# A change to a kernel

A Trainium2 kernel in Tile. Each change is traced through the code before it is run; then its result is given, and at the end why.

## The reference

~~~python
import numpy as np
import jax
import jax.numpy as jnp
def _softmax(x, axis=-1):
    return jax.nn.softmax(x, axis=axis)
def _gelu(x):
    return jax.nn.gelu(x, approximate=True)
def _silu(x):
    return jax.nn.silu(x)
def _sigmoid(x):
    return jax.nn.sigmoid(x)
def _layernorm(x, axis=-1, eps=1e-05):
    m = jnp.mean(x, axis=axis, keepdims=True)
    v = jnp.var(x, axis=axis, keepdims=True)
    return (x - m) / jnp.sqrt(v + eps)
def _scatter_add(tgt, idx, src, axis=0):
    return tgt.at[idx].add(src)
def _segment_sum(src, seg, n):
    return jax.ops.segment_sum(src, seg, n)
kernel_name = 'mk_adaln_ffn_d1_seqx_r4_4a0a41'
def setup_inputs(seed: int=0):
    np.random.seed(seed)
    _w = jnp.asarray
    def _rec_inputs():
        import jax
        import jax.numpy as jnp
        _rk = jax.random.key(seed)
        x = -7.109e-05 + 0.9999 * jax.random.normal(jax.random.fold_in(_rk, 1), (2, 1024, 256), jnp.float32)
        _lenS = 1024 - jax.random.randint(jax.random.fold_in(_rk, 7), (2,), 0, max(1, 1024 // 4) + 1, jnp.int32)
        _lenS2 = 1024 - jax.random.randint(jax.random.fold_in(_rk, 8), (2,), 0, max(1, 1024 // 4) + 1, jnp.int32)
        cond_1024 = 0.00191187 + 0.999416 * jax.random.normal(jax.random.fold_in(_rk, 11), (2, 256), jnp.float32)
        return (x, cond_1024)
    x, cond_1024 = _rec_inputs()
    def _L0_cond_setup():
        import jax, jax.numpy as jnp
        import numpy as np
        N, T, D, H = (64, 64, 256, 256)
        key = jax.random.key(seed)
        k1, k2, k3, k4 = jax.random.split(key, 4)
        x = jax.random.normal(k1, (N, T, D), dtype=jnp.float32)
        h0 = jax.random.normal(k2, (N, H), dtype=jnp.float32)
        Wx = jax.random.normal(k3, (D, H), dtype=jnp.float32) / jnp.sqrt(jnp.float32(D))
        Wh = jax.random.normal(k4, (H, H), dtype=jnp.float32) / jnp.sqrt(jnp.float32(H))
        b = jnp.zeros((H,), dtype=jnp.float32)
        return {'x': x, 'h0': h0, 'Wx': Wx, 'Wh': Wh, 'b': b}
    _L0_cond_all = _L0_cond_setup()
    _L0_cond_in = {k: v for k, v in _L0_cond_all.items() if k in ('Wx', 'Wh', 'b')}
    del _L0_cond_all
    def _L0_ffn_setup():
        import jax, jax.numpy as jnp
        import numpy as np
        B, S, H = (2, 512, 256)
        E, I, K = (8, 1024, 2)
        def _moe_forward(x, gate_w, wg, wu, wd):
            b, s, h = x.shape
            x_flat = x.reshape(-1, h)
            logits = x_flat @ gate_w.T
            top_v, top_i = jax.lax.top_k(logits, K)
            probs = jax.nn.softmax(top_v.astype(jnp.float32), axis=-1).astype(logits.dtype)
            one_hot = jax.nn.one_hot(top_i, E, dtype=probs.dtype)
            combine = jnp.einsum('tk,tke->et', probs, one_hot)
            def body(acc, ws):
                wge, wue, wde, we = ws
                hidden = jax.nn.silu(x_flat @ wge.T) * (x_flat @ wue.T)
                return (acc + we[:, None] * (hidden @ wde.T), None)
            out, _ = jax.lax.scan(body, jnp.zeros_like(x_flat), (wg, wu, wd, combine))
            return out.reshape(b, s, h)
        key = jax.random.key(seed)
        ks = jax.random.split(key, 5)
        scale_h = 1.0 / np.sqrt(H)
        scale_i = 1.0 / np.sqrt(I)
        x = jax.random.normal(ks[0], (B, S, H), dtype=jnp.float32)
        gate_w = jax.random.normal(ks[1], (E, H), dtype=jnp.float32) * scale_h
        wg = jax.random.normal(ks[2], (E, I, H), dtype=jnp.float32) * scale_h
        wu = jax.random.normal(ks[3], (E, I, H), dtype=jnp.float32) * scale_h
        wd = jax.random.normal(ks[4], (E, H, I), dtype=jnp.float32) * scale_i
        return {'x': x, 'gate_w': gate_w, 'wg': wg, 'wu': wu, 'wd': wd}
    _L0_ffn_all = _L0_ffn_setup()
    _L0_ffn_in = {k: v for k, v in _L0_ffn_all.items() if k in ('gate_w', 'wg', 'wu', 'wd')}
    del _L0_ffn_all
    return {'x': x, 'cond_1024': cond_1024, 'L0_cond_Wx': _L0_cond_in['Wx'], 'L0_cond_Wh': _L0_cond_in['Wh'], 'L0_cond_b': _L0_cond_in['b'], 'L0_ffn_gate_w': _L0_ffn_in['gate_w'], 'L0_ffn_wg': _L0_ffn_in['wg'], 'L0_ffn_wu': _L0_ffn_in['wu'], 'L0_ffn_wd': _L0_ffn_in['wd']}
def reference(x, cond_1024, L0_cond_Wx, L0_cond_Wh, L0_cond_b, L0_ffn_gate_w, L0_ffn_wg, L0_ffn_wu, L0_ffn_wd):
    import jax
    import jax.numpy as jnp
    def _L0_cond_ref(x, h0, Wx, Wh, b):
        import jax, jax.numpy as jnp
        import numpy as np
        N, T, D, H = (64, 64, 256, 256)
        xW = jnp.einsum('ntd,dh->nth', x, Wx) + b
        def step(prev_h, xw_t):
            next_h = jnp.tanh(xw_t + prev_h @ Wh)
            return (next_h, next_h)
        _, hs = jax.lax.scan(step, h0, jnp.swapaxes(xW, 0, 1))
        return jnp.swapaxes(hs, 0, 1)
    def _L0_ffn_ref(x, gate_w, wg, wu, wd):
        import jax, jax.numpy as jnp
        import numpy as np
        B, S, H = (2, 512, 256)
        E, I, K = (8, 1024, 2)
        def _moe_forward(x, gate_w, wg, wu, wd):
            b, s, h = x.shape
            x_flat = x.reshape(-1, h)
            logits = x_flat @ gate_w.T
            top_v, top_i = jax.lax.top_k(logits, K)
            probs = jax.nn.softmax(top_v.astype(jnp.float32), axis=-1).astype(logits.dtype)
            one_hot = jax.nn.one_hot(top_i, E, dtype=probs.dtype)
            combine = jnp.einsum('tk,tke->et', probs, one_hot)
            def body(acc, ws):
                wge, wue, wde, we = ws
                hidden = jax.nn.silu(x_flat @ wge.T) * (x_flat @ wue.T)
                return (acc + we[:, None] * (hidden @ wde.T), None)
            out, _ = jax.lax.scan(body, jnp.zeros_like(x_flat), (wg, wu, wd, combine))
            return out.reshape(b, s, h)
        return _moe_forward(x, gate_w, wg, wu, wd)
    x = x + _L0_ffn_ref(_L0_cond_ref(x, cond_1024, L0_cond_Wx, L0_cond_Wh, L0_cond_b), L0_ffn_gate_w, L0_ffn_wg, L0_ffn_wu, L0_ffn_wd)
    return x
_drawn_inputs = setup_inputs
def setup_inputs(seed=0):
    import zlib
    import numpy as np
    out = dict(_drawn_inputs(seed))
    spreads = {'L0_cond_b': (0.0, 0.1)}
    factors = {}
    for name, (base, spread) in spreads.items():
        noise = np.random.default_rng([zlib.crc32(name.encode()), seed]).standard_normal(out[name].shape)
        drawn = base * np.exp(spread * noise) if base else spread * noise
        out[name] = jnp.asarray(drawn.astype(out[name].dtype))
    for name, factor in factors.items():
        out[name] = (out[name] * factor).astype(out[name].dtype)
    return out
~~~

## The kernel

This version passes the check below. Parts that the changes do not touch are left out, as marked.

~~~python
import bisect
import heapq
from contextlib import ExitStack
import concourse.bass as bass
import concourse.tile as tile
from concourse import mybir
from concourse._compat import with_exitstack
F32 = mybir.dt.float32
F16 = mybir.dt.float16
I32 = mybir.dt.int32
U32 = mybir.dt.uint32
AF = mybir.ActivationFunctionType
ALU = mybir.AluOpType
AX = mybir.AxisListType
PSUM = bass.MemoryType.PSUM
DRAM = bass.MemoryType.DRAM
T, NB, D, E, I = 1024, 2, 256, 8, 1024
NTOK = T * NB
BLK = 128
CAP = NTOK
LROWS = E * CAP + BLK
PAD0 = NTOK
HROW = 256
REC = 8 + 12288
PIECES = [(0, 8 + 2048)] + [(8 + 2048 * j, 8 + 2048 * (j + 1)) for j in (1, 2, 3)] + [(8 + 8192 + 2048 * j, 8 + 8192 + 2048 * (j + 1)) for j in (0, 1)]
NWB = 5
EXP23 = float(1 << 23)
ROUNDS = [30] + [22] * 45 + [4]
FIRST_BLOCK_ROUND = 11
AHEAD = 0
FIRST = 16
KICK = 340
HALVES = 4
PRE = 1
def worst_pending(rounds, cap=BLK, n=E):
    s = [0] * (n + 1)
    def tidy(v):
        for k in range(2, n + 1):
            v[k] = min(v[k], int(v[k - 1] * k / (k - 1)))
        for k in range(n - 1, 0, -1):
            v[k] = min(v[k], v[k + 1])
    for f, nb in rounds:
        s = [0] + [s[k] + (f // 2 if k == 1 else f) for k in range(1, n + 1)]
        tidy(s)
        for _ in range(nb):
            m = [0] * (n + 1)
            for k in range(1, n + 1):
                a = s[k + 1] * k / (k + 1) if k < n else s[n] * (n - 1) / n
                m[k] = int(max(a, s[k] - cap, 0))
            s = m
            tidy(s)
    return s
def block_plan():
    per_round = [1 if FIRST_BLOCK_ROUND <= r < len(ROUNDS) - 1 else 0 for r in range(len(ROUNDS))]
    per_round[FIRST_BLOCK_ROUND] += AHEAD
    per_round[-2] += PRE
    s = worst_pending([(2 * NB * n, b) for n, b in zip(ROUNDS[:-1], per_round)])
    return per_round, [s[k] // k + NB * ROUNDS[-1] for k in range(1, E + 1)]
LAT = {"PE": 230, "ACT": 200, "DVE": 180, "POOL": 250, "SP": 100}
SELF = {"PE": 0, "ACT": 140, "DVE": 130, "POOL": 150, "SP": 0}
EDGE, EDGE_B = 700.0, 300.0
COLD, WARM = 750.0, 744.0
SLOT = 239.0
PAUSE = 7000.0
SLACK = 3000.0
BIG = 200000
QUEUED = 1500.0
RES = {
# ... lines 69 to 72 left out
class Task:
    __slots__ = ("eng", "dur", "fn", "preds", "succs", "prio", "ready", "start", "left", "dma", "fixed", "seq", "after")
class Plan:
    def __init__(self):
        self.tasks = []
        self.writer = {}
        self.readers = {}
    def add(self, eng, dur, fn, r=(), w=(), prio=9, dma=0, fixed=None, after=None):
        t = Task()
        t.eng, t.dur, t.fn, t.prio, t.dma, t.fixed, t.after = eng, dur, fn, prio, dma, fixed, after
        t.preds, t.succs, t.ready, t.start = {}, [], 0.0, None
        t.seq = len(self.tasks)
        for x in r:
            if x in self.writer:
                t.preds[self.writer[x].seq] = self.writer[x]
        for x in w:
            if x in self.writer:
                t.preds[self.writer[x].seq] = self.writer[x]
            for q in self.readers.get(x, ()):
                t.preds[q.seq] = q
        t.preds.pop(t.seq, None)
        for x in r:
            self.readers.setdefault(x, []).append(t)
        for x in w:
            self.writer[x] = t
            self.readers[x] = []
        self.tasks.append(t)
        return t
    def schedule(self, nsteps, kick=None, pauses=()):
        base = [0.0]
# ... lines 103 to 129 left out
        hw_free = [0.0]
        late = 0.0
        self.lates = []
        def free_end(t):
            return t.start + (t.dur * 1.92 if t.eng == "PE" and t.fixed is None and t.start < warm else t.dur)
        def edge(t, q):
            if (t.fixed is not None and q.fixed is not None) or t.start >= base[-1]:
                return 0.0
            return EDGE_B if t.prio >= 10 else EDGE
        def finish(t):
            nonlocal late
            if t.fixed is not None:
                late = max(late, t.ready - t.start)
                self.lates.append((t.ready - t.start, t))
            if t.dma:
                at = t.start + t.dur
                if t.eng == "SP":
                    at = hw_free[0] = max(hw_free[0] + 25.0, at) + 450.0
                dma_free[0] = max(at + 650.0, dma_free[0]) + 20.0 + t.dma / 360.0
                done = dma_free[0] + 950.0 + SLACK
            for q in t.succs:
                if t.dma:
                    at = done
                elif q.eng == t.eng:
                    at = free_end(t) + SELF[t.eng]
                else:
                    at = free_end(t) + LAT[t.eng] + edge(t, q)
                q.ready = max(q.ready, at)
                q.left -= 1
                if q.left == 0:
                    put(q)
        fixedq = []
        def put(q):
            if q.fixed is not None:
                heapq.heappush(fixedq, (base[q.fixed[0]] + q.fixed[1], q.seq, q))
            else:
                avail[q.eng].append(q)
        for t in self.tasks:
            t.left = len(t.preds)
# ... lines 169 to 173 left out
        done = 0
# ... lines 175 to 197 left out
        self.late = late
        self.end = max(t.start for t in self.tasks)
        return sorted(self.tasks, key=lambda t: (t.start, t.seq))
@with_exitstack
def rnn_moe_kernel(ctx: ExitStack, tc: tile.TileContext, xk, xtb, h0k, wx, wh, bias, gateT, wcat, out):
    nc = tc.nc
    ctx.enter_context(tc.manual_schedule(engines=None))
    cp = ctx.enter_context(tc.tile_pool(name="const", bufs=1))
    pp = ctx.enter_context(tc.tile_pool(name="psum", bufs=1, space=PSUM))
    dp = ctx.enter_context(tc.tile_pool(name="dram", bufs=1, space=DRAM))
    def sb(name, shape, dt=F32):
        return cp.tile([128] + list(shape), dt, name=name)
    def ps(name):
        return pp.tile([128, 512], F32, name=name)
    rec = dp.tile([E, 128, REC // 2], I32, name="rec")
    Ld = dp.tile([LROWS, 2], I32, name="Ld")
    Hd = dp.tile([NTOK + BLK, HROW], I32, name="Hd")
    XB = [ps(f"xb{i}") for i in range(3)]
    GU = [ps(f"gu{i}") for i in range(2)]
    YB, MR, MB = ps("yb"), ps("mr"), ps("mb")
    Wi = [sb(f"w{i}", [REC // 2], I32) for i in range(NWB)]
    W = [q.bitcast(F16) for q in Wi]
# ... lines 220 to 229 left out
    XQ = [(0, 1024), (1024, 2048), (2048, 3072), (3072, 3584), (3584, 4096)]
    def load_x(c0, c1):
        par, k, i0 = c0 // 2048, c0 // 1024 % 2, c0 % 1024
        nc.sync.dma_start(xall[:, c0:c1], xk[par, :, k].rearrange("p s b -> p (s b)")[:, i0 : i0 + c1 - c0])
# ... lines 234 to 257 left out
    def pow2(name, sq, n):
        a = sb(name + "_sq", [n])
        qi = sb(name + "_qi", [n], I32)
        q = sb(name + "_q", [n])
        return a, qi, q
    def scale_bits(o, q, mul, add):
        nc.vector.tensor_scalar(o, q, mul * EXP23, add * EXP23, ALU.mult, ALU.add)
    pid = sb("pid", [1])
# ... lines 266 to 268 left out
    iota8 = sb("iota8", [8])
    nc.vector.tensor_copy(iota8, iota8i)
    tie = sb("tie", [8])
# ... lines 272 to 278 left out
    padrow = sb("padrow", [1])
# ... lines 280 to 286 left out
    tailb = sb("tailb", [8])
    nc.vector.tensor_scalar(tailb, iota8, float(CAP), None, ALU.mult)
    headb = sb("headb", [8])
# ... lines 290 to 293 left out
    ttr = nc.vector.tensor_tensor_reduce
    def squares(e, src, col):
        w = src.shape[-1]
        if e == 0:
            nc.scalar.activation(junk32[0 : src.shape[0], 0:w], src, AF.Square, accum_out=acc[0 : src.shape[0], col : col + 1])
        else:
            ttr(junk32[0 : src.shape[0], 512 : 512 + w], src, src, 1.0, 0.0, ALU.mult, ALU.add, accum_out=acc[0 : src.shape[0], col : col + 1])
    squares(0, flat(wx32), 2)
    for q, (c0, c1) in enumerate(XQ):
# ... lines 303 to 330 left out
    zreg = nc.scalar.alloc_register("zscale")
    def split_x(f, src, c0, c1):
        d1, d2, sr = x1[f][:, :, c0:c1], x2[f][:, :, c0:c1], src[:, :, c0:c1]
        return (
            lambda: nc.scalar.activation(d1, sr, AF.Copy, scale=sx),
            lambda: nc.vector.scalar_tensor_tensor(d2, sr, sx, d1, ALU.mult, ALU.subtract),
        )
# ... lines 338 to 369 left out
    add = plan.add
# ... lines 371 to 378 left out
    def step_bank(t):
        f, s = bank_of[t]
        bank, res = (GU[t % 2], f"G{t % 2}") if t < 2 * FIRST else (XB[fbank[f]], f"xb{fbank[f]}")
        return bank.rearrange("p (m s b) -> p m s b", m=2, b=2)[:, :, s, :], res
    def fill_mm(xb, f, m, i, c0, c1, first):
        def go():
            lo, hi = m * 256 + c0, m * 256 + c1
# ... lines 386 to 393 left out
        return go
    def fill(f, t=0, done=0):
        par, s0, n = fills[f]
        fb = fbank[f]
        cuts = [done, 64, 128]
        cuts = [c for c in cuts if c <= n]
        gap = (2 * s0 - t - 8) / (14.0 * (len(cuts) - 1)) if s0 else 1.0
        if done:
            src, sr = xall5[:, par], [f"W2_{'d' if p >= 8 else 'g'}{p}{x}" for p in range(12) for x in ("", "l")] + ["W2_s"]
        else:
            src, sr = xs[f % 2], [f"xs{f % 2}"]
            add("SP", 60, lambda: nc.sync.dma_start(src[:, :, 0:n, :], xk[par, :, :, s0 : s0 + n, :]), w=sr, prio=0, dma=n * 2048)
        for c0, c1 in zip(cuts, cuts[1:]):
            fns = split_x(fb, src, c0, c1)
            add("ACT", 410, fns[0], r=sr, w=[f"x1{fb}_{c0 // 64}"], prio=0)
            add("DVE", 400, fns[1], r=sr + [f"x1{fb}_{c0 // 64}"], w=[f"x2{fb}_{c0 // 64}"], prio=0)
        i = 0
        for c0, c1 in zip(cuts, cuts[1:]):
            for m in range(2):
                for j in range(7):
                    rd = [f"x{2 if j > 4 else 1}{fb}_{c0 // 64}"] if j else []
                    add("PE", 56, fill_mm(XB[fb], f, m, j, 2 * c0, 2 * c1, i == 0), r=rd, w=[f"xb{fb}"], prio=0, after=t + int(i * gap))
                    i += 1
    def h0_mm(m, k):
        nc.tensor.matmul(step_bank(0)[0][:, m, :], whs[:, k, m * 128 : (m + 1) * 128], h032[:, k, :], start=m == 0 and k == 0, stop=False, skip_group_check=True)
# ... lines 419 to 425 left out
    hist = [(cp.tile([128, 2, n, 2], F16, name=f"h1_{r}"), cp.tile([128, 2, n, 2], F16, name=f"h2_{r}")) for r, n in enumerate(ROUNDS)]
# ... lines 427 to 431 left out
        def mms(part):
            if t == 0:
                return
            rp, jp = step_round[t - 1]
            a1, b1 = hist[rp]
            pairs = ((w1, a1), (w2, a1)) if part == 0 else ((w1, b1),)
            mm = [(wt, hv, jp, m, k) for wt, hv in pairs for m in range(2) for k in range(2)]
            for wt, hv, jp, m, k in mm:
                nc.tensor.matmul(z[:, m, :], wt[:, k, m * 128 : (m + 1) * 128], hv[:, k, jp, :], start=False, stop=True, skip_group_check=True)
# ... lines 441 to 445 left out
        add("DVE", 75, lambda: nc.vector.tensor_tensor(h2n, z, h1n, ALU.subtract), r=[f"z{t}", f"h1_{t}", xb], w=[f"h{t}"], fixed=(t + 1, 17.0))
# ... lines 447 to 452 left out
    def stage(e):
        return Wi[3 + e % 2].bitcast(F32)
    def prep(e):
        st, wb, p2 = stage(e), W[e % 3], e % 2
        sres, wres = f"W{3 + p2}", f"W{e % 3}"
        A = lambda n: f"{n}{p2}"
        for c in range(3):
            add("SP", 60, lambda c=c: nc.sync.dma_start(st[:, c * 2048 : (c + 1) * 2048], wcat[e, :, c * 2048 : (c + 1) * 2048]), w=[f"{sres}_{c}"], prio=3, dma=1 << 20)
        for p in range(12):
            src = st[:, p * 512 : (p + 1) * 512]
            res = f"{sres}_{p // 4}"
            if p % 3 == 0:
                add("DVE", 610, lambda src=src, p=p: nc.vector.tensor_tensor_reduce(junk[:, 0], src, src, 1.0, 0.0, ALU.mult, ALU.add, accum_out=qacc[:, p2, p : p + 1]), r=[res], w=[A("qacc") + f"_{p}", "junk0"], prio=3)
            else:
                add("ACT", 560, lambda src=src, p=p: nc.scalar.activation(junk[:, 1], src, AF.Square, accum_out=qacc[:, p2, p : p + 1]), r=[res], w=[A("qacc") + f"_{p}", "junk1"], prio=3)
        add("DVE", 90, lambda: nc.vector.tensor_reduce(q3[:, p2], qacc[:, p2].rearrange("p (a b) -> p a b", a=3), AX.X, ALU.add), r=[A("qacc") + f"_{p}" for p in range(12)], w=[A("q3")], prio=3)
        add("PE", 60, lambda: nc.tensor.matmul(MB[:, 0:3], onesf[:, 0:128], q3[:, p2], start=True, stop=True), r=[A("q3")], w=["MB"], prio=3)
        add("DVE", 80, lambda: nc.vector.tensor_copy(qe["a"][:, p2], MB[:, 0:3]), r=["MB"], w=[A("qea")], prio=3)
        add("DVE", 80, lambda: nc.vector.tensor_single_scalar(qe["i"][:, p2], qe["a"][:, p2].bitcast(I32), 24, ALU.logical_shift_right), r=[A("qea")], w=[A("qei")], prio=3)
        add("DVE", 80, lambda: nc.vector.tensor_copy(qe["f"][:, p2], qe["i"][:, p2]), r=[A("qei")], w=[A("qef")], prio=3)
        add("DVE", 80, lambda: scale_bits(qe["s"][:, p2], qe["f"][:, p2], -1.0, 204.0), r=[A("qef")], w=[A("qes")], prio=3)
        qf, qq = qe["f"], qo
        add("DVE", 80, lambda: scale_bits(qo[:, p2, 0:1], qf[:, p2, 0:1], 1.0, 50.0), r=[A("qef")], w=[A("qo0")], prio=3)
        add("DVE", 80, lambda: scale_bits(qo[:, p2, 1:2], qf[:, p2, 0:1], -1.0, 192.0), r=[A("qef")], w=[A("qo1")], prio=3)
        add("DVE", 80, lambda: nc.vector.tensor_reduce(qt[:, p2, 0:1], qf[:, p2], AX.X, ALU.add), r=[A("qef")], w=[A("qt0")], prio=3)
        for c, off in ((1, -81.0), (2, -92.0)):
            add("DVE", 80, lambda c=c, off=off: nc.vector.tensor_scalar(qt[:, p2, c : c + 1], qt[:, p2, 0:1], off, 1.0, ALU.add, ALU.max), r=[A("qt0")], w=[A(f"qt{c}")], prio=3)
            add("DVE", 80, lambda c=c: nc.vector.tensor_scalar(qo[:, p2, c + 1 : c + 2], qt[:, p2, c : c + 1], 254.0, EXP23, ALU.min, ALU.mult), r=[A(f"qt{c}")], w=[A(f"qo{c + 1}")], prio=3)
        add("DVE", 80, lambda: nc.vector.tensor_copy(Wi[e % 3][:, 0:4], qo[:, p2]), r=[A(f"qo{c}") for c in range(4)], w=[wres + "_s"], prio=3)
        for p in range(12):
            src = st[:, p * 512 : (p + 1) * 512]
            sc = qe["s"][:, p2, p // 4 : p // 4 + 1].bitcast(F32)
            if p < 8:
                gv = wb[:, 8:8200].rearrange("p (j t k h c) -> p t k h j c", j=4, t=2, k=2, h=2)
                ty, k, j0 = p // 4, (p % 4) // 2, (p % 2) * 2
                hi, lo = gv[:, ty, k, 0, j0 : j0 + 2, :], gv[:, ty, k, 1, j0 : j0 + 2, :]
            else:
                dv = wb[:, 8200:REC].rearrange("p (i h c) -> p i h c", h=2, c=256)
                i0 = (p - 8) * 2
                hi, lo = dv[:, i0 : i0 + 2, 0, :], dv[:, i0 : i0 + 2, 1, :]
            s_in = src.rearrange("p (i c) -> p i c", i=2)
            res, part = f"{sres}_{p // 4}", wres + ("_d" if p >= 8 else "_g")
            if p % 2:
                add("DVE", 340, lambda hi=hi, s_in=s_in, sc=sc: nc.vector.tensor_scalar(hi, s_in, sc, None, ALU.mult), r=[res, A("qes")], w=[f"{part}{p}"], prio=3)
            else:
                add("ACT", 560, lambda hi=hi, s_in=s_in, sc=sc: nc.scalar.activation(hi, s_in, AF.Copy, scale=sc), r=[res, A("qes")], w=[f"{part}{p}"], prio=3)
            add("DVE", 610, lambda hi=hi, lo=lo, s_in=s_in, sc=sc: nc.vector.scalar_tensor_tensor(lo, s_in, sc, hi, ALU.mult, ALU.subtract), r=[res, f"{part}{p}", A("qes")], w=[f"{part}{p}l"], prio=3)
        allr = [f"{wres}_{'d' if p >= 8 else 'g'}{p}{x}" for p in range(12) for x in ("", "l")] + [wres + "_s"]
        add("SP", 60, lambda: nc.sync.dma_start(rec[e], Wi[e % 3]), r=allr, w=[f"rec{e}"], prio=3, dma=REC * 256)
        for x in allr:
            plan.readers.setdefault(x, [])
    NR = 5
# ... lines 505 to 511 left out
    def routing(r):
        R = ROUNDS[r]
        n = NB * R
        m = 2 * n
        t0 = sum(ROUNDS[:r])
        v = r % NR
        B = rb[v]
        X = lambda s: f"{s}_r{v}"
        h1, h2 = hist[r]
        hk = lambda h, k: h[:, k].rearrange("p s b -> p (s b)")
        hd = B["hd"].rearrange("p (h c) -> p h c", h=2)[:, :, 0 : 2 * m].rearrange("p h (k c) -> p h k c", k=2)
        steps = [f"h{t}" for t in range(t0, t0 + R)]
        MRT = MR.bitcast(F16)
        PR = 1
        TT, TS = nc.vector.tensor_tensor, nc.vector.tensor_scalar
        for i in range(2):
            src = (h1, h2)[i].rearrange("p k s b -> p k (s b)").unsqueeze(2).to_broadcast([128, 2, 2, n])
            add("ACT", 270, lambda i=i, src=src: nc.scalar.copy(hd[:, i].rearrange("p k (d c) -> p k d c", d=2), src), r=steps, w=[X(f"hd{i}")], prio=PR)
        def logits():
            ops = [(0, g1), (0, g2), (1, g1)]
            for i, (hh, gg) in enumerate(ops):
                for k in range(2):
                    nc.tensor.matmul(MR[:m, 256:264], hd[:, hh, k], gg[:, k], start=i == 0 and k == 0, stop=i == 2 and k == 1, skip_group_check=True)
        add("PE", 170, logits, r=[X("hd0"), X("hd1"), "gate"], w=["MR"], prio=PR)
        for q in range(4):
            add("PE", 58, lambda q=q: nc.tensor.transpose(MRT[:n, q * 128 : (q + 1) * 128], hk((h1, h2)[q // 2], q % 2), ident), r=steps, w=["MR"], prio=PR)
        add("DVE", 80, lambda: nc.vector.tensor_copy(B["lg"][:m], MR[:m, 256:264]), r=["MR"], w=[X("lg")], prio=PR)
        add("ACT", 490, lambda: nc.scalar.copy(B["hrow"].bitcast(F16)[:n], MRT[:n, 0:512]), r=["MR"], w=[X("hrow")], prio=PR)
        add("DVE", 80, lambda: nc.vector.max(B["mx"][:m], B["lg"][:m]), r=[X("lg")], w=[X("mx")], prio=PR)
        add("DVE", 80, lambda: nc.vector.max_index(B["ix"][:m], B["mx"][:m], B["lg"][:m]), r=[X("lg"), X("mx")], w=[X("ix")], prio=PR)
        add("DVE", 80, lambda: TT(B["dd"][:m], B["mx"][:m, 1:2], B["mx"][:m, 0:1], ALU.subtract), r=[X("mx")], w=[X("dd")], prio=PR)
        add("DVE", 80, lambda: TT(B["df"][:m], B["ix"][:m, 1:2], B["ix"][:m, 0:1], ALU.subtract), r=[X("ix")], w=[X("df")], prio=PR)
        add("DVE", 135, lambda: nc.vector.scalar_tensor_tensor(B["sel"][:m], B["df"][:m], half[R][:m], B["ix"][:m, 0:1], ALU.mult, ALU.add), r=[X("ix"), X("df")], w=[X("sel")], prio=PR)
        add("DVE", 135, lambda: TS(B["oh"][:m], iota8[:m], B["sel"][:m], None, ALU.is_equal), r=[X("sel")], w=[X("oh")], prio=PR)
        def counts():
            nc.tensor.matmul(MR[:m, 264:272], tri[:m, :m], B["oh"][:m], start=True, stop=True)
            nc.tensor.matmul(MR[:, 272:280], onesh[:m, :], B["oh"][:m], start=True, stop=True)
        add("PE", 58, counts, r=[X("oh")], w=["MR"], prio=PR)
        add("ACT", 190, lambda: nc.scalar.activation(B["th"][:m], B["dd"][:m], AF.Tanh, scale=ghalf[:m]), r=[X("dd")], w=[X("th")], prio=PR)
        add("DVE", 80, lambda: TS(B["pair"][:m, 0:1], basep[R][:m], float(NB * t0), None, ALU.add), w=[X("pair0")], prio=PR)
        add("DVE", 135, lambda: TS(B["pair"].bitcast(F32)[:m, 1:2], B["th"][:m], sgn[R][:m], 0.5, ALU.mult, ALU.add), r=[X("th")], w=[X("pair1")], prio=PR)
        add("SP", 60, lambda: nc.sync.dma_start(Hd[NB * t0 : NB * t0 + n, :], B["hrow"][:n]), r=[X("hrow")], w=["Hd"], prio=PR, dma=n * HROW * 4)
        add("DVE", 80, lambda: TT(B["pos"][:m], MR[:m, 264:272], tailb[:m], ALU.add), r=["MR", "tailb"], w=[X("pos")], prio=PR)
        add("DVE", 80, lambda: TT(tailb, MR[:, 272:280], tailb, ALU.add), r=["MR"], w=["tailb"], prio=PR)
        add("DVE", 90, lambda: nc.vector.tensor_tensor_reduce(B["jk"][:m], B["oh"][:m], B["pos"][:m], 1.0, 0.0, ALU.mult, ALU.add, accum_out=B["a"][:m]), r=[X("oh"), X("pos")], w=[X("a"), X("jk")], prio=PR)
        add("DVE", 80, lambda: nc.vector.tensor_copy(B["ai"][:m], B["a"][:m]), r=[X("a")], w=[X("ai")], prio=PR)
        add("POOL", 1060, lambda: nc.gpsimd.indirect_dma_start(Ld, bass.IndirectOffsetOnAxis(B["ai"][:m, 0:1], 0), B["pair"][:m], None, bounds_check=LROWS - 1, oob_is_err=True), r=[X("ai"), X("pair0"), X("pair1")], w=["Ld"], prio=PR, dma=m * 512)
    ND = 5
    db = {}
    for v in range(ND):
        db[v] = dict(
            pend=sb(f"pend{v}", [8]), key=sb(f"key{v}", [8]), mx=sb(f"kmx{v}", [1]), oh=sb(f"boh{v}", [8]), npv=sb(f"npv{v}", [2]),
            dv=sb(f"dv{v}", [2]), di=sb(f"di{v}", [2], I32), jk=sb(f"bjk{v}", [3, 8]), mk=sb(f"mk{v}", [1]), lt=sb(f"lt{v}", [2], I32),
            idf=sb(f"idf{v}", [2]), ii=sb(f"ii{v}", [1], I32), xr=sb(f"xr{v}", [HROW], I32), py=sb(f"py{v}", [2]),
        )
    xT = [sb(f"xT{v}", [2, 2, 128], F16) for v in range(2)]
# ... lines 568 to 570 left out
    H2 = [sb(f"H2_{v}", [8, 128], F16) for v in range(2)]
    yt = [sb(f"yt{v}", [256]) for v in range(2)]
    yo = [sb(f"yo{v}", [256]) for v in range(2)]
    pend8, key8, top8 = sb("pend8", [8]), sb("key8", [8]), sb("top8", [8])
    ix8 = sb("ix8", [8], U32)
    ix8f = sb("ix8f", [8])
    def final_order():
        PR = 2
        add("DVE", 80, lambda: nc.vector.tensor_sub(pend8, tailb, headb), r=["tailb", "headb"], w=["pend8"], prio=PR)
        add("DVE", 80, lambda: nc.vector.scalar_tensor_tensor(key8, pend8, 8.0, tie, ALU.mult, ALU.add), r=["pend8"], w=["key8"], prio=PR)
        add("DVE", 80, lambda: nc.vector.max(top8, key8), r=["key8"], w=["top8"], prio=PR)
        add("DVE", 80, lambda: nc.vector.max_index(ix8, top8, key8), r=["key8", "top8"], w=["ix8"], prio=PR)
        add("DVE", 80, lambda: nc.vector.tensor_copy(ix8f, ix8), r=["ix8"], w=["ix8f"], prio=PR)
    def block(i, n, pos=None, w=BLK, off=0):
        v, u = i % ND, i % 2
        B = db[v]
        wb, wi, wr = W[n % NWB], Wi[n % NWB], f"W{n % NWB}"
        X = lambda s: f"{s}_b{v}"
        PR = 2
        TT, TS = nc.vector.tensor_tensor, nc.vector.tensor_scalar
        ttr = nc.vector.tensor_tensor_reduce
        oh = B["oh"]
        if pos is None:
            add("DVE", 80, lambda: TT(B["pend"], tailb, headb, ALU.subtract), r=["tailb", "headb"], w=[X("pend")], prio=PR)
            add("DVE", 80, lambda: nc.vector.scalar_tensor_tensor(B["key"], B["pend"], 8.0, tie, ALU.mult, ALU.add), r=[X("pend")], w=[X("key")], prio=PR)
            add("DVE", 80, lambda: nc.vector.tensor_reduce(B["mx"], B["key"], AX.X, ALU.max), r=[X("key")], w=[X("kmx")], prio=PR)
            add("DVE", 135, lambda: TS(B["oh"], B["key"], B["mx"], None, ALU.is_equal), r=[X("key"), X("kmx")], w=[X("boh")], prio=PR)
            add("DVE", 80, lambda: ttr(B["jk"][:, 2], oh, iota8, 1.0, 0.0, ALU.mult, ALU.add, accum_out=B["dv"][:, 1:2]), r=[X("boh")], w=[X("dv1"), X("jk2")], prio=PR)
        else:
            add("DVE", 135, lambda: TS(B["oh"], iota8, ix8f[:, pos : pos + 1], None, ALU.is_equal), r=["ix8f"], w=[X("boh")], prio=PR)
            add("DVE", 80, lambda: TT(B["pend"], tailb, headb, ALU.subtract), r=["tailb", "headb"], w=[X("pend")], prio=PR)
            add("DVE", 80, lambda: nc.vector.memset(B["dv"][:, 1:2], 0.0), w=[X("dv1")], prio=PR)
        add("DVE", 80, lambda: ttr(B["jk"][:, 0], oh, B["pend"], 1.0, 0.0, ALU.mult, ALU.add, accum_out=B["npv"][:, 0:1]), r=[X("boh"), X("pend")], w=[X("npv"), X("jk0")], prio=PR)
        if off:
            add("DVE", 80, lambda: TS(B["npv"][:, 0:1], B["npv"][:, 0:1], float(-off), 0.0, ALU.add, ALU.max), w=[X("npv")], prio=PR)
        add("DVE", 80, lambda: TS(B["npv"][:, 1:2], B["npv"][:, 0:1], float(w), None, ALU.min), r=[X("npv")], w=[X("npm")], prio=PR)
        add("DVE", 80, lambda: ttr(B["jk"][:, 1], oh, headb, 1.0, 0.0, ALU.mult, ALU.add, accum_out=B["dv"][:, 0:1]), r=[X("boh"), "headb"], w=[X("dv0"), X("jk1")], prio=PR)
        if off:
            add("DVE", 80, lambda: TS(B["dv"][:, 0:1], B["dv"][:, 0:1], float(off), None, ALU.add), w=[X("dv0")], prio=PR)
        if pos is None:
            add("DVE", 135, lambda: nc.vector.scalar_tensor_tensor(headb, oh, B["npv"][:, 1:2], headb, ALU.mult, ALU.add), r=[X("boh"), X("npm")], w=["headb"], prio=PR)
        add("DVE", 80, lambda: nc.vector.tensor_copy(B["di"], B["dv"]), r=[X("dv0"), X("dv1")], w=[X("di")], prio=PR)
        def load_list():
            off = nc.sync.value_load(B["di"][0:1, 0:1], min_val=0, max_val=LROWS - BLK)
            nc.sync.dma_start(B["lt"], Ld[bass.ds(off, BLK)])
        add("SP", 500, load_list, r=[X("di"), "Ld"], w=[X("lt")], prio=PR, dma=BLK * 256)
        ex = [None]
        ereg = (B["di"][0:1, 1:2], X("di")) if pos is None else (ix8[0:1, pos : pos + 1], "ix8")
        def expert():
            ex[0] = nc.sync.value_load(ereg[0], min_val=0, max_val=E - 1)
        if not off:
            add("SP", 330, expert, r=[ereg[1]], w=[X("ereg")], prio=PR)
        def wload(c0, c1):
            return lambda: nc.sync.dma_start(wi[:, c0:c1], rec[bass.ds(ex[0], 1), :, c0:c1].rearrange("o p c -> p (o c)"))
        allrec = [f"rec{q}" for q in range(E)]
        prevw = [f"{wr}_{'d' if p >= 8 else 'g'}{p}{x}" for p in range(12) for x in ("", "l")] + [wr + "_s"] + [f"{wr}_{c}" for c in range(3)]
        for q, (c0, c1) in enumerate(PIECES if not off else []):
            add("SP", 60, wload(c0 // 2, c1 // 2), r=[X("ereg")] + allrec, w=[f"{wr}p{q}"] + (prevw if n < NWB else []), prio=PR, dma=(c1 - c0) * 256)
        scal = wi.bitcast(F32)[:, 0:4]
        add("DVE", 135, lambda: TS(B["mk"], pid, B["npv"][:, 1:2], None, ALU.is_lt), r=[X("npm")], w=[X("mk")], prio=PR)
        add("DVE", 80, lambda: TT(B["idf"][:, 0:1], B["lt"][:, 0:1], padrow, ALU.subtract), r=[X("lt")], w=[X("idf0")], prio=PR)
        add("DVE", 135, lambda: nc.vector.scalar_tensor_tensor(B["idf"][:, 1:2], B["idf"][:, 0:1], B["mk"], padrow, ALU.mult, ALU.add), r=[X("idf0"), X("mk")], w=[X("idf1")], prio=PR)
        add("DVE", 80, lambda: nc.vector.tensor_copy(B["ii"], B["idf"][:, 1:2]), r=[X("idf1")], w=[X("ii")], prio=PR)
        add("POOL", 1060, lambda: nc.gpsimd.indirect_dma_start(B["xr"][:w], None, Hd, bass.IndirectOffsetOnAxis(B["ii"][:w, 0:1], 0), bounds_check=NTOK + BLK - 1, oob_is_err=True), r=[X("ii"), "Hd"], w=[X("xr")], prio=PR, dma=w * HROW * 4)
        MBT = MB.bitcast(F16)
        pe = w / 2.4 + 2.7
        for q in range(4):
            add("PE", pe, lambda q=q: nc.tensor.transpose(MBT[:, q * 128 : q * 128 + w], B["xr"].bitcast(F16)[:w, q * 128 : (q + 1) * 128], ident[:w, :w]), r=[X("xr")], w=["MB"], prio=PR)
        add("ACT", 190 + w * 4 / 1.2 * 0.7, lambda: nc.scalar.copy(xT[u].rearrange("p a k c -> p (a k) c")[:, :, :w], MBT[:, 0:512].rearrange("p (a c) -> p a c", a=4)[:, :, :w]), r=["MB"], w=[f"xT{u}"], prio=PR)
        add("DVE", 135, lambda: TS(B["py"], scal[:, 2:4], B["lt"].bitcast(F32)[:, 1:2], None, ALU.mult), r=[X("lt"), wr + "p0"], w=[X("py")], prio=PR)
        two = lambda q: q.rearrange("p (a c) -> p a c", a=2)[:, :, :w]
        act, dve = 150 + 2 * w / 1.2, 75 + 2 * w / 0.96
        PB = 10 + i
        for j in range(4):
            gu = GU[j % 2]
            gr = f"G{j % 2}"
            mms = [(ty, b2, k, hw, hx) for ty in range(2) for b2 in range(2) for k in range(2) for hw, hx in ((0, 0), (0, 1), (1, 0))]
            nh = HALVES if w == BLK else 0
            pieces = [(q, 0, w) for q in mms[: len(mms) - nh]] + [(q, c, c + 64) for q in mms[len(mms) - nh :] for c in (0, 64)]
            parts = []
            for n, ((ty, b2, k, hw, hx), t0, t1) in enumerate(pieces):
                col = ty * 256 + b2 * 128
                c0 = 8 + j * 2048 + ty * 1024 + k * 512 + hw * 256 + b2 * 128
                def go(col=col, c0=c0, hx=hx, k=k, st=n == 0, gu=gu, t0=t0, t1=t1):
                    nc.tensor.matmul(gu[:, col + t0 : col + t1], wb[:, c0 : c0 + 128], xT[u][:, hx, k, t0:t1], start=st, stop=False, skip_group_check=True)
                parts.append(f"{gr}_{n}")
                add("PE", pe if t1 - t0 == w else 29, go, r=[f"{wr}p{j}", f"xT{u}"] + ([gr] if n else []), w=[parts[-1]] if n else [gr, parts[-1]], prio=PB)
            jj = (4 * i + j) % 2
            j3 = (4 * i + j) % 3
            add("ACT", act, lambda gu=gu, jj=jj: nc.scalar.activation(two(sil[jj]), two(gu[:, 0:256]), AF.Silu, scale=scal[:, 0:1]), r=parts + [wr + "p0"], w=[f"sil{jj}"], prio=PB)
            add("DVE", dve + 60, lambda gu=gu, jj=jj, j3=j3: nc.vector.scalar_tensor_tensor(two(hL[j3]), two(gu[:, 256:512]), scal[:, 1:2], two(sil[jj]), ALU.mult, ALU.mult), r=parts + [f"sil{jj}", wr + "p0"], w=[f"hL{j3}"], prio=PB)
# ... lines 662 to 664 left out
            add("DVE", dve, lambda hv1=hv1, hv2=hv2, j3=j3: nc.vector.scalar_tensor_tensor(hv2, hv1, -2048.0, two(hL[j3]), ALU.mult, ALU.add), r=[f"hL{j3}", f"H1_{u}_{j}"], w=[f"H2_{u}_{j}"], prio=PB)
        st = [True]
        for j in range(4):
            for b2 in range(2):
                ib = 2 * j + b2
                c0 = 8200 + ib * 512
                for hh, dl, yo0 in ((0, 0, 0), (0, 256, 0), (1, 0, 256)):
                    src = (H1, H2)[hh]
                    def go(src=src, ib=ib, c0=c0 + dl, yo0=yo0, s=st[0]):
                        nc.tensor.matmul(YB[:w, yo0 : yo0 + 256], src[u][:, ib, :w], wb[:, c0 : c0 + 256], start=s, stop=False, skip_group_check=True)
                    add("PE", 110, go, r=[f"H{hh + 1}_{u}_{j}", f"{wr}p{4 + j // 2}"], w=["YB"], prio=PB)
                    st[0] = False
        add("DVE", 400, lambda: TS(yt[u][:w], YB[:w, 0:256], B["py"][:w, 0:1], None, ALU.mult), r=["YB", X("py")], w=[f"yt{u}"], prio=PB)
        add("DVE", 400, lambda: nc.vector.scalar_tensor_tensor(yo[u][:w], YB[:w, 256:512], B["py"][:w, 1:2], yt[u][:w], ALU.mult, ALU.add), r=["YB", X("py"), f"yt{u}"], w=[f"yo{u}"], prio=PB)
        add("POOL", 1060, lambda: nc.gpsimd.indirect_dma_start(out, bass.IndirectOffsetOnAxis(B["ii"][:w, 0:1], 0), yo[u][:w], None, bounds_check=NTOK + BLK - 1, oob_is_err=True, compute_op=ALU.add), r=[X("ii"), f"yo{u}"], w=["out"], prio=PB, dma=w * 2048)
    per_round, widths = block_plan()
    for dur, fn in (
        (80, lambda: scale_bits(sg[:, 0:1], q5[:, 3:4], -1.0, 204.0)),
        (80, lambda: scale_bits(sg[:, 1:2], q5[:, 3:4], 1.0, 50.0)),
# ... lines 684 to 691 left out
    fill(1, 0, FIRST)
    for e in range(E):
        prep(e)
    nblk = 0
    t = 0
    last_step = {}
    prev_user = {f: max(q for q in range(f) if fbank[q] == fbank[f]) for f in range(3, len(fills))}
    for tt, (f, s) in bank_of.items():
        last_step[f] = max(last_step.get(f, 0), tt)
    for r, n in enumerate(ROUNDS):
        for _ in range(n):
            while next_fill < len(fills) and (next_fill < 3 or t > last_step[prev_user[next_fill]]):
                fill(next_fill, t)
                next_fill += 1
            step(t)
            t += 1
        routing(r)
        for _ in range(per_round[r]):
            block(nblk, nblk)
            nblk += 1
        if r == len(ROUNDS) - 2:
            final_order()
    nw = nblk
    for pos, w in enumerate(widths):
        parts = -(-w // BLK)
        sub = -(-w // parts)
        for q in range(parts):
            block(nblk, nw, pos, sub, q * sub)
            nblk += 1
        nw += 1
    order = plan.schedule(T, KICK)
    for q in order:
        q.fn()
def kernel(x, cond_1024, L0_cond_Wx, L0_cond_Wh, L0_cond_b, L0_ffn_gate_w, L0_ffn_wg, L0_ffn_wu, L0_ffn_wd):
    import numpy as np
    import concourse.bacc as bacc
    from concourse.bass_utils import run_bass_kernel_spmd as run
    arrays = layouts(np, x, cond_1024, L0_cond_Wx, L0_cond_Wh, L0_cond_b, L0_ffn_gate_w, L0_ffn_wg, L0_ffn_wu, L0_ffn_wd)
    nc = bacc.Bacc("TRN2", target_bir_lowering=False, num_devices=1)
    args = [nc.dram_tensor(n, a.shape, mybir.dt.from_np(a.dtype), kind="ExternalInput").ap() for n, a in arrays.items()]
    args.append(nc.dram_tensor("out_dram", (NTOK + BLK, D), F32, kind="ExternalOutput").ap())
    with tile.TileContext(nc) as tc:
        rnn_moe_kernel(tc, *args)
    got = run(nc, [arrays], core_ids=[0]).results[0]["out_dram"]
    return np.ascontiguousarray(got[:NTOK].reshape(T, NB, D).swapaxes(0, 1))
def layouts(np, x, h0, wx, wh, b, gate, wg, wu, wd):
    c = np.ascontiguousarray
# ... lines 739 to 753 left out
~~~

## The check

Each version is built for the chip and then run in the instruction-level simulator with its race detector on. The run must end, and the outputs must be finite and agree with the reference within bounds. A version can fail by a data race, a semaphore race, a deadlock, NaN or inf, wrong values, a read of memory that it has not written, or a refusal by the build. The simulator fills memory that was never written with NaN and refuses most reads of bytes that still belong to an earlier tile. Tile gives a tile its slot at its first write; tiles of one tag take their slots in the order in which the code first writes them, while other ready work may be reordered; a deadlock over slots is found when the kernel is built.

## Change 1, to the kernel above

~~~diff
--- before.py
+++ after.py
@@ -32,6 +32,8 @@
 KICK = 340
 HALVES = 4
 PRE = 1
+EARLY = 2
+NEARLY = 0
 def worst_pending(rounds, cap=BLK, n=E):
     s = [0] * (n + 1)
     def tidy(v):
@@ -54,15 +56,18 @@
     per_round = [1 if FIRST_BLOCK_ROUND <= r < len(ROUNDS) - 1 else 0 for r in range(len(ROUNDS))]
     per_round[FIRST_BLOCK_ROUND] += AHEAD
     per_round[-2] += PRE
-    s = worst_pending([(2 * NB * n, b) for n, b in zip(ROUNDS[:-1], per_round)])
-    return per_round, [s[k] // k + NB * ROUNDS[-1] for k in range(1, E + 1)]
+    def left(n):
+        return worst_pending([(2 * NB * q, b) for q, b in zip(ROUNDS[:n], per_round)])
+    a, b = left(len(ROUNDS) - EARLY), left(len(ROUNDS) - 1)
+    early = [a[k] // k + NB * sum(ROUNDS[-EARLY:]) for k in range(E - NEARLY + 1, E + 1)]
+    return per_round, early, [b[k] // k + NB * ROUNDS[-1] for k in range(1, E - NEARLY + 1)]
 LAT = {"PE": 230, "ACT": 200, "DVE": 180, "POOL": 250, "SP": 100}
 SELF = {"PE": 0, "ACT": 140, "DVE": 130, "POOL": 150, "SP": 0}
 EDGE, EDGE_B = 700.0, 300.0
 COLD, WARM = 750.0, 744.0
 SLOT = 239.0
 PAUSE = 7000.0
-SLACK = 3000.0
+SLACK, SLACK_T = 3000.0, 500.0
 BIG = 200000
 QUEUED = 1500.0
 RES = {
@@ -146,7 +151,7 @@
                 if t.eng == "SP":
                     at = hw_free[0] = max(hw_free[0] + 25.0, at) + 450.0
                 dma_free[0] = max(at + 650.0, dma_free[0]) + 20.0 + t.dma / 360.0
-                done = dma_free[0] + 950.0 + SLACK
+                done = dma_free[0] + 950.0 + (SLACK if at < base[-1] else SLACK_T)
             for q in t.succs:
                 if t.dma:
                     at = done
@@ -571,73 +576,75 @@
     H2 = [sb(f"H2_{v}", [8, 128], F16) for v in range(2)]
     yt = [sb(f"yt{v}", [256]) for v in range(2)]
     yo = [sb(f"yo{v}", [256]) for v in range(2)]
-    pend8, key8, top8 = sb("pend8", [8]), sb("key8", [8]), sb("top8", [8])
-    ix8 = sb("ix8", [8], U32)
-    ix8f = sb("ix8f", [8])
-    def final_order():
+    order_t = [(sb(f"okey{q}", [8]), sb(f"otop{q}", [8]), sb(f"oix{q}", [8], U32), sb(f"oixf{q}", [8])) for q in range(2)]
+    early_mask = sb("early_mask", [8])
+    def final_order(q):
+        key, top, ix, ixf = order_t[q]
         PR = 2
-        add("DVE", 80, lambda: nc.vector.tensor_sub(pend8, tailb, headb), r=["tailb", "headb"], w=["pend8"], prio=PR)
-        add("DVE", 80, lambda: nc.vector.scalar_tensor_tensor(key8, pend8, 8.0, tie, ALU.mult, ALU.add), r=["pend8"], w=["key8"], prio=PR)
-        add("DVE", 80, lambda: nc.vector.max(top8, key8), r=["key8"], w=["top8"], prio=PR)
-        add("DVE", 80, lambda: nc.vector.max_index(ix8, top8, key8), r=["key8", "top8"], w=["ix8"], prio=PR)
-        add("DVE", 80, lambda: nc.vector.tensor_copy(ix8f, ix8), r=["ix8"], w=["ix8f"], prio=PR)
-    def block(i, n, pos=None, w=BLK, off=0):
+        res = f"order{q}"
+        add("DVE", 80, lambda: nc.vector.tensor_sub(key, tailb, headb), r=["tailb", "headb"], w=[res], prio=PR)
+        add("DVE", 80, lambda: nc.vector.scalar_tensor_tensor(key, key, 8.0, tie, ALU.mult, ALU.add), w=[res], prio=PR)
+        if q and NEARLY:
+            add("DVE", 80, lambda: nc.vector.scalar_tensor_tensor(key, early_mask, -1e6, key, ALU.mult, ALU.add), r=["early_mask"], w=[res], prio=PR)
+        add("DVE", 80, lambda: nc.vector.max(top, key), w=[res], prio=PR)
+        add("DVE", 80, lambda: nc.vector.max_index(ix, top, key), w=[res], prio=PR)
+        add("DVE", 80, lambda: nc.vector.tensor_copy(ixf, ix), w=[res], prio=PR)
+        if not q:
+            add("DVE", 135, lambda: nc.vector.tensor_scalar(early_mask, key, top[:, E - NEARLY : E - NEARLY + 1], None, ALU.is_le), r=[res], w=["early_mask"], prio=PR)
+    def weights(n, ap, res):
+        wi, wr = Wi[n % NWB], f"W{n % NWB}"
+        ex = [None]
+        def expert():
+            ex[0] = nc.sync.value_load(ap, min_val=0, max_val=E - 1)
+        def wload(c0, c1):
+            return lambda: nc.sync.dma_start(wi[:, c0:c1], rec[bass.ds(ex[0], 1), :, c0:c1].rearrange("o p c -> p (o c)"))
+        add("SP", 330, expert, r=[res], w=[f"ereg{n}"], prio=2)
+        allrec = [f"rec{q}" for q in range(E)]
+        prevw = [f"{wr}_{'d' if p >= 8 else 'g'}{p}{x}" for p in range(12) for x in ("", "l")] + [wr + "_s"] + [f"{wr}_{c}" for c in range(3)]
+        for q, (c0, c1) in enumerate(PIECES):
+            add("SP", 60, wload(c0 // 2, c1 // 2), r=[f"ereg{n}"] + allrec, w=[f"{wr}p{q}"] + (prevw if n < NWB else []), prio=2, dma=(c1 - c0) * 256)
+    def block(i, n, pick=None, w=BLK, off=0):
         v, u = i % ND, i % 2
         B = db[v]
         wb, wi, wr = W[n % NWB], Wi[n % NWB], f"W{n % NWB}"
         X = lambda s: f"{s}_b{v}"
-        PR = 2
+        PR = 2 if pick is None else 7 + i
         TT, TS = nc.vector.tensor_tensor, nc.vector.tensor_scalar
         ttr = nc.vector.tensor_tensor_reduce
         oh = B["oh"]
-        if pos is None:
+        if pick is None:
             add("DVE", 80, lambda: TT(B["pend"], tailb, headb, ALU.subtract), r=["tailb", "headb"], w=[X("pend")], prio=PR)
             add("DVE", 80, lambda: nc.vector.scalar_tensor_tensor(B["key"], B["pend"], 8.0, tie, ALU.mult, ALU.add), r=[X("pend")], w=[X("key")], prio=PR)
             add("DVE", 80, lambda: nc.vector.tensor_reduce(B["mx"], B["key"], AX.X, ALU.max), r=[X("key")], w=[X("kmx")], prio=PR)
             add("DVE", 135, lambda: TS(B["oh"], B["key"], B["mx"], None, ALU.is_equal), r=[X("key"), X("kmx")], w=[X("boh")], prio=PR)
             add("DVE", 80, lambda: ttr(B["jk"][:, 2], oh, iota8, 1.0, 0.0, ALU.mult, ALU.add, accum_out=B["dv"][:, 1:2]), r=[X("boh")], w=[X("dv1"), X("jk2")], prio=PR)
+            add("DVE", 80, lambda: nc.vector.tensor_copy(B["di"][:, 1:2], B["dv"][:, 1:2]), r=[X("dv1")], w=[X("di1")], prio=PR)
+            weights(n, B["di"][0:1, 1:2], X("di1"))
         else:
-            add("DVE", 135, lambda: TS(B["oh"], iota8, ix8f[:, pos : pos + 1], None, ALU.is_equal), r=["ix8f"], w=[X("boh")], prio=PR)
+            which, pos = pick
+            add("DVE", 135, lambda: TS(B["oh"], iota8, order_t[which][3][:, pos : pos + 1], None, ALU.is_equal), r=[f"order{which}"], w=[X("boh")], prio=PR)
             add("DVE", 80, lambda: TT(B["pend"], tailb, headb, ALU.subtract), r=["tailb", "headb"], w=[X("pend")], prio=PR)
-            add("DVE", 80, lambda: nc.vector.memset(B["dv"][:, 1:2], 0.0), w=[X("dv1")], prio=PR)
+        add("DVE", 80, lambda: ttr(B["jk"][:, 1], oh, headb, 1.0, 0.0, ALU.mult, ALU.add, accum_out=B["dv"][:, 0:1]), r=[X("boh"), "headb"], w=[X("dv0"), X("jk1")], prio=PR)
+        add("DVE", 135, lambda: TS(B["di"][:, 0:1], pid, B["dv"][:, 0:1], float(off), ALU.add, ALU.add), r=[X("dv0")], w=[X("di0")], prio=PR)
         add("DVE", 80, lambda: ttr(B["jk"][:, 0], oh, B["pend"], 1.0, 0.0, ALU.mult, ALU.add, accum_out=B["npv"][:, 0:1]), r=[X("boh"), X("pend")], w=[X("npv"), X("jk0")], prio=PR)
         if off:
             add("DVE", 80, lambda: TS(B["npv"][:, 0:1], B["npv"][:, 0:1], float(-off), 0.0, ALU.add, ALU.max), w=[X("npv")], prio=PR)
         add("DVE", 80, lambda: TS(B["npv"][:, 1:2], B["npv"][:, 0:1], float(w), None, ALU.min), r=[X("npv")], w=[X("npm")], prio=PR)
-        add("DVE", 80, lambda: ttr(B["jk"][:, 1], oh, headb, 1.0, 0.0, ALU.mult, ALU.add, accum_out=B["dv"][:, 0:1]), r=[X("boh"), "headb"], w=[X("dv0"), X("jk1")], prio=PR)
-        if off:
-            add("DVE", 80, lambda: TS(B["dv"][:, 0:1], B["dv"][:, 0:1], float(off), None, ALU.add), w=[X("dv0")], prio=PR)
-        if pos is None:
+        if pick is None:
             add("DVE", 135, lambda: nc.vector.scalar_tensor_tensor(headb, oh, B["npv"][:, 1:2], headb, ALU.mult, ALU.add), r=[X("boh"), X("npm")], w=["headb"], prio=PR)
-        add("DVE", 80, lambda: nc.vector.tensor_copy(B["di"], B["dv"]), r=[X("dv0"), X("dv1")], w=[X("di")], prio=PR)
-        def load_list():
-            off = nc.sync.value_load(B["di"][0:1, 0:1], min_val=0, max_val=LROWS - BLK)
-            nc.sync.dma_start(B["lt"], Ld[bass.ds(off, BLK)])
-        add("SP", 500, load_list, r=[X("di"), "Ld"], w=[X("lt")], prio=PR, dma=BLK * 256)
-        ex = [None]
-        ereg = (B["di"][0:1, 1:2], X("di")) if pos is None else (ix8[0:1, pos : pos + 1], "ix8")
-        def expert():
-            ex[0] = nc.sync.value_load(ereg[0], min_val=0, max_val=E - 1)
-        if not off:
-            add("SP", 330, expert, r=[ereg[1]], w=[X("ereg")], prio=PR)
-        def wload(c0, c1):
-            return lambda: nc.sync.dma_start(wi[:, c0:c1], rec[bass.ds(ex[0], 1), :, c0:c1].rearrange("o p c -> p (o c)"))
-        allrec = [f"rec{q}" for q in range(E)]
-        prevw = [f"{wr}_{'d' if p >= 8 else 'g'}{p}{x}" for p in range(12) for x in ("", "l")] + [wr + "_s"] + [f"{wr}_{c}" for c in range(3)]
-        for q, (c0, c1) in enumerate(PIECES if not off else []):
-            add("SP", 60, wload(c0 // 2, c1 // 2), r=[X("ereg")] + allrec, w=[f"{wr}p{q}"] + (prevw if n < NWB else []), prio=PR, dma=(c1 - c0) * 256)
+        add("POOL", 1060, lambda: nc.gpsimd.indirect_dma_start(B["lt"][:w], None, Ld, bass.IndirectOffsetOnAxis(B["di"][:w, 0:1], 0), bounds_check=LROWS - 1, oob_is_err=True), r=[X("di0"), "Ld"], w=[X("lt")], prio=PR, dma=BLK * 512)
         scal = wi.bitcast(F32)[:, 0:4]
         add("DVE", 135, lambda: TS(B["mk"], pid, B["npv"][:, 1:2], None, ALU.is_lt), r=[X("npm")], w=[X("mk")], prio=PR)
-        add("DVE", 80, lambda: TT(B["idf"][:, 0:1], B["lt"][:, 0:1], padrow, ALU.subtract), r=[X("lt")], w=[X("idf0")], prio=PR)
-        add("DVE", 135, lambda: nc.vector.scalar_tensor_tensor(B["idf"][:, 1:2], B["idf"][:, 0:1], B["mk"], padrow, ALU.mult, ALU.add), r=[X("idf0"), X("mk")], w=[X("idf1")], prio=PR)
-        add("DVE", 80, lambda: nc.vector.tensor_copy(B["ii"], B["idf"][:, 1:2]), r=[X("idf1")], w=[X("ii")], prio=PR)
+        add("DVE", 80, lambda: TT(B["idf"][:w, 0:1], B["lt"][:w, 0:1], padrow[:w], ALU.subtract), r=[X("lt")], w=[X("idf0")], prio=PR)
+        add("DVE", 135, lambda: nc.vector.scalar_tensor_tensor(B["idf"][:w, 1:2], B["idf"][:w, 0:1], B["mk"][:w], padrow[:w], ALU.mult, ALU.add), r=[X("idf0"), X("mk")], w=[X("idf1")], prio=PR)
+        add("DVE", 80, lambda: nc.vector.tensor_copy(B["ii"][:w], B["idf"][:w, 1:2]), r=[X("idf1")], w=[X("ii")], prio=PR)
         add("POOL", 1060, lambda: nc.gpsimd.indirect_dma_start(B["xr"][:w], None, Hd, bass.IndirectOffsetOnAxis(B["ii"][:w, 0:1], 0), bounds_check=NTOK + BLK - 1, oob_is_err=True), r=[X("ii"), "Hd"], w=[X("xr")], prio=PR, dma=w * HROW * 4)
         MBT = MB.bitcast(F16)
         pe = w / 2.4 + 2.7
         for q in range(4):
             add("PE", pe, lambda q=q: nc.tensor.transpose(MBT[:, q * 128 : q * 128 + w], B["xr"].bitcast(F16)[:w, q * 128 : (q + 1) * 128], ident[:w, :w]), r=[X("xr")], w=["MB"], prio=PR)
         add("ACT", 190 + w * 4 / 1.2 * 0.7, lambda: nc.scalar.copy(xT[u].rearrange("p a k c -> p (a k) c")[:, :, :w], MBT[:, 0:512].rearrange("p (a c) -> p a c", a=4)[:, :, :w]), r=["MB"], w=[f"xT{u}"], prio=PR)
-        add("DVE", 135, lambda: TS(B["py"], scal[:, 2:4], B["lt"].bitcast(F32)[:, 1:2], None, ALU.mult), r=[X("lt"), wr + "p0"], w=[X("py")], prio=PR)
+        add("DVE", 135, lambda: TS(B["py"][:w], scal[:w, 2:4], B["lt"].bitcast(F32)[:w, 1:2], None, ALU.mult), r=[X("lt"), wr + "p0"], w=[X("py")], prio=PR)
         two = lambda q: q.rearrange("p (a c) -> p a c", a=2)[:, :, :w]
         act, dve = 150 + 2 * w / 1.2, 75 + 2 * w / 0.96
         PB = 10 + i
@@ -677,7 +684,7 @@
         add("DVE", 400, lambda: TS(yt[u][:w], YB[:w, 0:256], B["py"][:w, 0:1], None, ALU.mult), r=["YB", X("py")], w=[f"yt{u}"], prio=PB)
         add("DVE", 400, lambda: nc.vector.scalar_tensor_tensor(yo[u][:w], YB[:w, 256:512], B["py"][:w, 1:2], yt[u][:w], ALU.mult, ALU.add), r=["YB", X("py"), f"yt{u}"], w=[f"yo{u}"], prio=PB)
         add("POOL", 1060, lambda: nc.gpsimd.indirect_dma_start(out, bass.IndirectOffsetOnAxis(B["ii"][:w, 0:1], 0), yo[u][:w], None, bounds_check=NTOK + BLK - 1, oob_is_err=True, compute_op=ALU.add), r=[X("ii"), f"yo{u}"], w=["out"], prio=PB, dma=w * 2048)
-    per_round, widths = block_plan()
+    per_round, early, late = block_plan()
     for dur, fn in (
         (80, lambda: scale_bits(sg[:, 0:1], q5[:, 3:4], -1.0, 204.0)),
         (80, lambda: scale_bits(sg[:, 1:2], q5[:, 3:4], 1.0, 50.0)),
@@ -692,7 +699,7 @@
     fill(1, 0, FIRST)
     for e in range(E):
         prep(e)
-    nblk = 0
+    nblk = nw = 0
     t = 0
     last_step = {}
     prev_user = {f: max(q for q in range(f) if fbank[q] == fbank[f]) for f in range(3, len(fills))}
@@ -707,18 +714,29 @@
             t += 1
         routing(r)
         for _ in range(per_round[r]):
-            block(nblk, nblk)
+            block(nblk, nw)
             nblk += 1
+            nw += 1
+        if NEARLY and r == len(ROUNDS) - EARLY - 1:
+            final_order(0)
+            first_early = nw
+            for q in range(NEARLY):
+                weights(nw, order_t[0][2][0:1, E - NEARLY + q : E - NEARLY + q + 1], "order0")
+                nw += 1
         if r == len(ROUNDS) - 2:
-            final_order()
-    nw = nblk
-    for pos, w in enumerate(widths):
+            final_order(1)
+    final = [] if not NEARLY else [((0, E - NEARLY + q), w, first_early + q) for q, w in enumerate(early)]
+    for q, w in enumerate(late):
+        final.append(((1, q), w, nw))
+        nw += 1
+    for pick, w, n in final:
         parts = -(-w // BLK)
         sub = -(-w // parts)
+        if pick[0]:
+            weights(n, order_t[1][2][0:1, pick[1] : pick[1] + 1], "order1")
         for q in range(parts):
-            block(nblk, nw, pos, sub, q * sub)
+            block(nblk, n, pick, sub, q * sub)
             nblk += 1
-        nw += 1
     order = plan.schedule(T, KICK)
     for q in order:
         q.fn()
~~~

### Trace

**Step 1. Hunks in order.**
- Constants: `EARLY = 2`, `NEARLY = 0`.
- `block_plan` returns three lists; `early` is new.
- `SLACK_T` = 500 enters the DMA estimate in `finish`.
- `final_order(q)` works on `order_t[q]` (four [128,8] tiles each), plus `early_mask`.
- `weights(n, ap, res)` takes the expert register and the six record loads out of `block`; the name is now `ereg{n}`.
- `block`: `pick` replaces `pos`; `di` is written column by column; the `dv` column 1 memset goes; the list load moves from an SP dynamic slice to a POOL gather into `lt[:w]`; `idf`, `ii` and `py` narrow to `:w`; the front priority of final blocks is `7 + i`.
- Main loop: `nw` counts weight loads, and `final` holds the last picks.

**Step 2. `block_plan`.** `NEARLY = 0`, so `range(E - NEARLY + 1, E + 1)` is range(9, 9), and `early` is empty. `late` runs over k = 1..8 with `left(len(ROUNDS) - 1)`, which zips `ROUNDS[:-1]` with `per_round`: the old expression. `left(len - 2)` is computed and unused. ROUNDS has 47 entries; `per_round` is 1 for r = 11..44 and 2 at r = 45, giving 36 blocks in the loop. Widths are unchanged.

**Step 3. `SLACK_T`.** Is `at` bound where it is read? `at = t.start + t.dur` precedes it inside `if t.dma`. `base` belongs to the enclosing `schedule`. The value changes only estimated ready times. A task is still put forward only at `q.left == 0`, with a ready time past its predecessors' starts, so for a task that is not `fixed` a predecessor is emitted before its successor, as far as the printed lines go; the remainder of `schedule` is left out. A DMA that lands later than estimated costs a wait, since Tile forms the semaphores from the emitted accesses.

**Step 4. `final_order(1)`.** It is called once, at r = 45. Six steps reduce to five, as `if q and NEARLY` is false. Each has `w=[res]`, and `add` makes the previous writer of a `w` name a predecessor, so sub, scale, max, max_index and copy form a chain. In-place `key` reads and writes the same elements. The first reads `tailb` and `headb` by name, after block 35's `headb` write. `order_t[0]` and `early_mask` are never written; does anything read them? `final` holds only `(1, q)` picks, and the `final_order(0)` branch is guarded by `NEARLY`. Unwritten tiles have no reader.

**Step 5. Picks in the tail.** For late q = 0: pick (1, 0), n = 36, buffer `Wi[1]`; `weights(36, oix1[0:1, 0:1], "order1")` is added before its blocks. Middle q = 4: n = 40, `Wi[0]`. Last q = 7: n = 43, `Wi[3]`. If `w > 128`, both parts use the same n and one load, as `if not off` did before. `headb` is not advanced in a pick; part two starts at `float(off)` and has its count reduced by `-off`. This agrees with the old arithmetic.

**Step 6. Weight buffers.** Can a record load overwrite weights in use? `weights(n)` writes `W{n%5}p{q}`, and all readers of block n-5 (matmuls with `p{j}` and `p{4 + j // 2}`, `scal` users with `p0`) were added earlier in plan order, so they are predecessors. For n < 5, `prevw` still names the preparation pieces, and the preps were all added before. `allrec` covers the DRAM records.

**Step 7. The expert register.** Old `ereg_b{v}` limited live values to five. `ereg{n}` has no reuse, so up to eight final `value_load`s can be issued on SP before their loads find free buffers. Does a register get overwritten? Each `weights` call has its own `ex` cell and its own loaded value, and every load names `ereg{n}`. Eight live values plus address arithmetic is more pressure than before, while the list-offset load has gone. The Trainium skill does not give the register count; no printed line shows an overflow. This stays a small risk.

**Step 8. Column 1 of `di`.** In-loop: ttr writes `dv1`, copy reads `dv1` and writes `di1`, SP reads `di1`. Block i+5 rewriting `di1` has the expert read as predecessor. In a pick nobody reads `dv[:, 1:2]` or `di[:, 1:2]`, so the removed memset leaves no reader behind.

**Step 9. Column 0 of `di`.** `TS(di0, pid, dv0, float(off), add, add)` has a [P,1] fp32 pointer scalar and an immediate, with an int32 output, like the `pair` write in `routing`. `pid` is the partition index by its use in `mk`. Every partition needs `dv0`: `oh` and `headb` are full 128-row tiles, and `headb` carries the same value in each, since counts come through an all-ones matmul. Row p therefore reads head + off + p, which was row p of the old slice. Values stay below 2^24, so they are exact. The `headb` read now stands before `npv`, and still before the `headb` update.

**Step 10. Bounds and unwritten rows.** Is any new row touched? The old load took rows head+off to head+off+127 of `Ld`; the gather takes the first w of these. The range is a subset, so initialisation needed before (left out) is sufficient. `LROWS - 1` is 16511; a head at the end of the last expert, 16384, plus 127 is exactly legal. Old `max_val=LROWS - BLK` is the same limit.

**Step 11. Scatter and gather of `Ld` on the POOL queue.** Queue order does not order two DMAs: the DMA page of the Trainium skill says that a dependent DMA must wait for the first's completion semaphore. Here the scatter writes tile `Ld` and the gather reads it, both passed as the whole tile, so Tile sees read-after-write; the next round's scatter sees write-after-read. In the plan the names `r=[.., "Ld"]` and `w=["Ld"]` keep the emission order. The gather has the form of the `Hd` gather, with 8-byte rows that the scatter already uses. Neither side is PSUM.

**Step 12. Narrowed rows.** `lt[:w]` feeds `idf[:w]`, `ii[:w]`, `py[:w]`. Consumers: `ii[:w]` in both indirect DMAs, `py[:w]` in both final scalings, `xr[:w]` in the transposes. `mk` is full width from a full `npv`. Nothing reads rows w..127. Padding rows where `mk` is 0 become `padrow`, as before.

**Step 13. Priority and space.** Final blocks begin at i = 36, so the front priority is 43 and up, below their `PB`; in `edge` it selects `EDGE_B`, a timing term. SBUF growth is at most four 32-byte tiles per partition.

**Step 14. Weighing.** No step followed a fault to an end. The riskiest new access is the POOL gather of `Ld` right behind scatters on the same queue; `r=[X("di0"), "Ld"]` together with the whole-tile operand closes it. What remains is register pressure from `ereg{n}` and left-out scheduler lines. The forecast is that the version passes.

Verdict before the run: it passes the check (chance of passing: 85 in 100).

### Result

The version passed the check.

## Why change 1 passed

A near version gave wrong values:

~~~text
output 0 (2, 1024, 256): relative error 5.468e-02 (under 2e-2 is asked for); farthest at (0, 1003, 165): 0.18587994575500488 for -0.984265923500061
~~~

From that version to this one:

~~~diff
--- before.py
+++ after.py
@@ -728,5 +728,4 @@
     final = [] if not NEARLY else [((0, E - NEARLY + q), w, first_early + q) for q, w in enumerate(early)]
     for q, w in enumerate(late):
-        weights(nw, order_t[1][2][0:1, q : q + 1], "order1")
         final.append(((1, q), w, nw))
         nw += 1
@@ -734,4 +733,6 @@
         parts = -(-w // BLK)
         sub = -(-w // parts)
+        if pick[0]:
+            weights(n, order_t[1][2][0:1, pick[1] : pick[1] + 1], "order1")
         for q in range(parts):
             block(nblk, n, pick, sub, q * sub)
~~~

The easiest place to break is the reuse of five record buffers by eight final loads. `Plan.add` orders tasks only by the order in which they are added: a reader depends on the latest earlier writer of the name. The code supplies this rule.

The near version called `weights(nw, ...)` for all of n = 36 to 43 before any final block was added. With `Wi[n % NWB]`, loads 41, 42 and 43 write the same buffers, under the same `W1`, `W2` and `W3` piece names, as loads 36, 37 and 38. The blocks of picks 0, 1 and 2 were added afterwards, so their reads depended on the later load and used the records of picks 5, 6 and 7. Those bytes were written and finite, and every access was ordered. That fits a message reporting only relative error 5.468e-02. That its farthest element, at time 1003, belongs to such a block is likely, not shown.

In the passing version, `if pick[0]:` followed by `weights(n, ...)` stands directly before `block(nblk, n, pick, sub, q * sub)`. When load 41 is added, all parts of the block using n = 36 are already recorded as readers of its pieces, so the load must follow them. Both parts of a split expert share one load.

The trace in hindsight. The forecast was right. Step 6 decided it, on the placement fixed in step 5: "all readers of block n-5" were "added earlier in plan order", which is exactly what the near version loses. Recounted: 36 blocks in the loop, buffers 1, 0 and 3 for n = 36, 40 and 43, last `Ld` row 16511, four more 32-byte tiles. Step 14 ranked the `Ld` gather as riskiest, while the near run shows the placement of `weights` to be at least as delicate. The pass settles the register doubt of step 7 for this build, and the `Ld` initialisation and scheduler lines on which steps 3 and 10 leaned, for the simulator only. A run on a chip: not run.

To carry over. When a load into a rotating buffer is split from its consumer in a plan that derives order from the order of `add` calls, check that load n + `NWB` is added only after every reader of load n has been added.
